# A change to a kernel

A Trainium2 kernel in Tile for eight cores. Each change is traced through the code before it is run; then its result is given, and at the end why.

## The inputs

The reference program's inputs, by name, type and shape, before any split over the cores:

~~~text
x: bfloat16 [8, 128, 48, 48]
L0_conv_Wq: bfloat16 [128, 160]
L0_conv_bq: bfloat16 [128]
L0_conv_Wk: bfloat16 [128, 160]
L0_conv_bk: bfloat16 [128]
L0_conv_Wv: bfloat16 [128, 160]
L0_conv_bv: bfloat16 [128]
L1_ffn_W: bfloat16 [128, 128]
L1_ffn_V: bfloat16 [128, 128]
L1_ffn_gamma: bfloat16 [128]
L1_ffn_beta: bfloat16 [128]
~~~

## The kernel

This version passes the check below.

~~~python
from contextlib import ExitStack
import numpy as np
import ml_dtypes
import concourse.bass as bass
import concourse.tile as tile
from concourse.libnrt import PhysicalAddress, get_dma_mask_from_physical, logical_to_physical_core_id
from concourse import mybir
F32 = mybir.dt.float32
BF16 = mybir.dt.bfloat16
AF = mybir.ActivationFunctionType
OP = mybir.AluOpType
N = 2304
NB = 18
G = 6
GN = 384
W = 6
DEN_MIN = 1e-30
DEN_MAX = 1e30
VPOW_MAX = 256.0
RESERVE = 8
TAIL1 = 6.0
TAILS = (8.5, 8.0, 6.0, 4.5, 6.0, 0.0, 0.0)
ZLAG = 2.0
AC = 0
AHEAD = 4
HOLD = ()
WXLAG = 1.2
LA = 4
SPIN = 8
PARTS = ((0, 288, 2, 1), (288, 576, 4, 2), (864, 624, 6, 2), (1488, 816, 6, 2))
def input_shard_spec():
    return {"x": (("core_a", "core_b", "hbm"), None, None, None)}
def _pos_table():
    d, side = 16, 48
    pe = np.array(
        [[p / np.power(10000.0, 2 * (j // 2) / d) for j in range(d)] if p != 0 else np.zeros(d) for p in range(side)]
    )
    pe[1:, 0::2] = np.sin(pe[1:, 0::2])
    pe[1:, 1::2] = np.cos(pe[1:, 1::2])
    t = pe.astype(np.float32).reshape(d, side)
    px = np.broadcast_to(t[:, :, None], (d, side, side))
    py = np.broadcast_to(t[:, None, :], (d, side, side))
    rows = np.zeros((128, N), np.float32)
    rows[0:32] = np.concatenate([px, py], axis=0).reshape(32, N)
    rows[32] = 1.0
    rows[64] = 1.0
    return rows
def scan_order():
    n = range(len(PARTS))
    cols = [nt // l for _, nt, l, _ in PARTS]
    act = [0.1415 + 0.000846 * c for c in cols]
    gap = [0.37 + 0.000513 * c for c in cols]
    due = [13.1 / N * sum(p[1] for p in PARTS[:i]) for i in n]
    left = [W + p[2] for p in PARTS]
    ready = [0.0] * len(PARTS)
    clock, turns = 0.0, []
    while any(left):
        live = [i for i in n if left[i]]
        first = min(max(ready[i], clock) for i in live)
        i = max(
            (i for i in live if max(ready[i], clock) <= first),
            key=lambda i: ready[i] + left[i] * (act[i] + gap[i]) - due[i],
        )
        clock = first + act[i]
        ready[i] = max(clock + gap[i], 1.25)
        left[i] -= 1
        turns.append(i)
    new = sorted(n, key=turns.index)
    return new + [i for k, i in enumerate(turns) if i in turns[:k]]
def kernel(tc, ins, outs):
    nc = tc.nc
    x = ins["x"]
    pe_dram = nc.inline_tensor(_pos_table().astype(ml_dtypes.bfloat16), name="pos_emb")
    gmat = np.kron(np.eye(32), np.full((4, 4), 0.25)).astype(np.float32)
    g_dram = nc.inline_tensor(gmat, name="gn_groups")
    with ExitStack() as st:
        cst = st.enter_context(tc.tile_pool(name="cst", bufs=1))
        big = st.enter_context(tc.tile_pool(name="big", bufs=1))
        wk = st.enter_context(tc.tile_pool(name="wk", bufs=2))
        ep = st.enter_context(tc.tile_pool(name="ep", bufs=10))
        ring = st.enter_context(tc.psum_pool(name="ring", bufs=2))
        early = ExitStack()
        p1 = early.enter_context(tc.psum_pool(name="p1", bufs=1))
        psum = {"s": p1}
        def aux_tile(shape, dtype, name):
            return ring.tile(shape, dtype, tag="acc", name=name)
        xs = big.tile([128, N], BF16, name="xs")
        xf = x.rearrange("b c h w -> (b c) (h w)")
        ident = cst.tile([128, 128], BF16, name="ident")
        wnat = cst.tile([128, 3, 160], BF16, name="wnat")
        w1n = cst.tile([128, 128], BF16, name="w1n")
        v1n = cst.tile([128, 128], BF16, name="v1n")
        gm = cst.tile([128, 128], F32, name="gm")
        pe = cst.tile([128, N], BF16, name="pe")
        col = cst.tile([128, 4], BF16, name="col")
        bvrow = cst.tile([1, 128], BF16, name="bvrow")
        nc.gpsimd.memset(ident[:], 0.0)
        nc.gpsimd.affine_select(
            out=ident[:], in_=ident[:], compare_op=OP.not_equal, fill=1.0, base=0, pattern=[[-1, 128]], channel_multiplier=1
        )
        for c0, c1 in ((0, 384), (384, 768), (768, 1536), (1536, N)):
            nc.sync.dma_start(out=xs[:, c0:c1], in_=xf[:, c0:c1])
        for i, n in enumerate(("q", "k", "v")):
            nc.sync.dma_start(out=wnat[:, i, :], in_=ins["L0_conv_W" + n][:, :])
        nc.sync.dma_start(out=gm[:], in_=g_dram[:, :])
        nc.sync.dma_start(out=pe[:], in_=pe_dram[:, :])
        nc.sync.dma_start(out=w1n[:], in_=ins["L1_ffn_W"][:, :])
        nc.sync.dma_start(out=v1n[:], in_=ins["L1_ffn_V"][:, :])
        nc.gpsimd.dma_start(out=bvrow[:], in_=ins["L0_conv_bv"].rearrange("(o p) -> o p", o=1))
        for i, n in enumerate(("L0_conv_bq", "L0_conv_bk", "L1_ffn_gamma", "L1_ffn_beta")):
            nc.gpsimd.dma_start(out=col[:, i : i + 1], in_=ins[n].rearrange("(p o) -> p o", o=1))
        dum = cst.tile([128, 512], BF16, name="dum")
        nc.vector.memset(dum[:], 0.0)
        def spin(n, width):
            pd = p1.tile([128, 512], F32, tag="acc1", bufs=2, name="pd")
            for _ in range(n):
                nc.tensor.matmul(pd[:, 0:width], lhsT=dum[:, 0:128], rhs=dum[:, 0:width], start=True, stop=True)
        vx = big.tile([128, NB, 129], BF16, name="vx")
        zx = big.tile([128, NB, 129], BF16, name="zx")
        mhalf = cst.tile([128, 4], F32, name="mhalf")
        nc.gpsimd.memset(mhalf[:], -0.5)
        m128 = cst.tile([128, 1], F32, name="m128")
        nc.gpsimd.memset(m128[:], -128.0)
        ones = cst.tile([128, 1], F32, name="ones")
        nc.gpsimd.memset(ones[:], 1.0)
        phalf = cst.tile([128, 1], F32, name="phalf")
        nc.gpsimd.memset(phalf[:], 0.5)
        tri = cst.tile([128, 128], BF16, name="tri")
        nc.gpsimd.memset(tri[:], 1.0)
        nc.gpsimd.affine_select(
            out=tri[:], in_=tri[:], compare_op=OP.is_ge, fill=0.0, base=0, pattern=[[1, 128]], channel_multiplier=-1
        )
        nc.gpsimd.memset(vx[:, :, 128:129], 1.0)
        nc.gpsimd.memset(zx[:, :, 128:129], 1.0)
        wp = cst.tile([128, 3, 128], BF16, name="wp")
        nc.vector.memset(wp[:], 0.0)
        st6 = cst.tile([128, 6, 6], F32, name="st6")
        for i in range(6):
            nc.vector.bn_stats(st6[:, i, :], xs[:, i * GN : (i + 1) * GN])
        mv = cst.tile([128, 2], F32, name="mv")
        nc.vector.bn_aggr(mv[:], st6[:].rearrange("p a b -> p (a b)"))
        nc.vector.scalar_tensor_tensor(
            out=mv[:, 1:2], in0=mv[:, 0:1], scalar=mv[:, 0:1], in1=mv[:, 1:2], op0=OP.mult, op1=OP.add
        )
        order = ExitStack()
        order.enter_context(tc.manual_schedule(engines={mybir.EngineType.PE}))
        xT = big.tile([128, NB, 128], BF16, name="xT")
        def x_transposes(b0):
            ptx = p1.tile([128, 2, 4, 128], BF16, tag="s", bufs=2, padded_shape=[128, 2, 8, 128], name="ptx")
            for j in range(6):
                nc.tensor.transpose(ptx[:, j // 3, j % 3, :], xs[:, (b0 + j) * 128 : (b0 + j + 1) * 128], ident[:])
            for h in range(2):
                nc.scalar.copy(xT[:, b0 + 3 * h : b0 + 3 * h + 3, :], ptx[:, h, 0:3, :])
        spin(5, 512)
        x_transposes(0)
        spin(1, 512)
        x_transposes(6)
        x_transposes(12)
        ptw = ring.tile([128, 8, 128], BF16, tag="acc", name="ptw")
        for i in range(3):
            nc.tensor.transpose(ptw[:, i, :], wnat[:, i, 0:128], ident[:])
            nc.tensor.transpose(ptw[0:32, 3 + i, :], wnat[:, i, 128:160], ident[:])
        wT = cst.tile([128, 3, 128], BF16, name="wT")
        nc.scalar.copy(wT[:], ptw[:, 0:3, :])
        nc.scalar.copy(wp[0:32, :, :], ptw[0:32, 3:6, :])
        w1T = cst.tile([128, 128], BF16, name="w1T")
        vhT = cst.tile([128, 128], BF16, name="vhT")
        def late_transposes():
            ptv = aux_tile([128, 2, 128], BF16, "ptv")
            nc.tensor.transpose(ptv[:, 0, :], w1n[:], ident[:])
            nc.tensor.transpose(ptv[:, 1, :], v1n[:], ident[:])
            nc.vector.tensor_copy(w1T[:], ptv[:, 0, :])
            nc.vector.tensor_scalar(out=vhT[:], in0=ptv[:, 1, :], scalar1=0.5, scalar2=None, op0=OP.mult)
        gp = ring.tile([128, 2], F32, tag="acc", name="gp")
        nc.tensor.matmul(gp[:], lhsT=gm[:], rhs=mv[:], start=True, stop=True)
        spin(7, 512)
        gs = cst.tile([128, 4], F32, name="gs")
        nc.vector.tensor_scalar(out=gs[:, 2:3], in0=gp[:, 0:1], scalar1=gp[:, 0:1], scalar2=None, op0=OP.mult)
        nc.vector.scalar_tensor_tensor(
            out=gs[:, 3:4], in0=gp[:, 1:2], scalar=1e-5, in1=gs[:, 2:3], op0=OP.add, op1=OP.subtract
        )
        nc.vector.tensor_copy(gs[:, 0:1], gp[:, 0:1])
        grs = cst.tile([128, 1], F32, name="grs")
        nc.gpsimd.tensor_tensor(out=grs[:], in0=gs[:, 3:4], in1=mhalf[:, 0:1], op=OP.pow)
        mhl = cst.tile([128, 2], BF16, name="mhl")
        nc.vector.tensor_copy(mhl[:, 0:1], gs[:, 0:1])
        nc.vector.tensor_sub(mhl[:, 1:2], gs[:, 0:1], mhl[:, 0:1])
        wS = cst.tile([128, 3, 128], BF16, name="wS")
        nc.vector.tensor_scalar(out=wS[:], in0=wT[:], scalar1=grs[:], scalar2=None, op0=OP.mult)
        bp = ring.tile([128, 512], F32, tag="acc", name="bp")
        for i in range(2):
            for h in range(2):
                nc.tensor.matmul(bp[:, i : i + 1], lhsT=wS[:, i, :], rhs=mhl[:, h : h + 1], start=h == 0, stop=h == 1)
        for h in range(2):
            nc.tensor.matmul(bp[0:1, 128:256], lhsT=mhl[:, h : h + 1], rhs=wS[:, 2, :], start=h == 0, stop=h == 1)
        bqk = cst.tile([128, 2], F32, name="bqk")
        nc.vector.tensor_sub(bqk[:], col[:, 0:2], bp[:, 0:2])
        bvr = cst.tile([1, 128], F32, name="bvr")
        nc.vector.tensor_sub(bvr[:], bvrow[:], bp[0:1, 128:256])
        nc.vector.tensor_copy(wp[32:33, 2, :], bvr[:])
        bvl = cst.tile([1, 128], BF16, name="bvl")
        nc.vector.tensor_copy(bvl[:], bvr[:])
        nc.vector.tensor_sub(wp[64:65, 2, :], bvr[:], bvl[:])
        hg = cst.tile([128, 1], F32, name="hg")
        hb0 = cst.tile([128, 1], F32, name="hb0")
        def scan_constants():
            ps = aux_tile([128, 1], F32, "vsum")
            nc.tensor.matmul(ps[:], lhsT=vhT[:], rhs=vx[:, 0, 128:129], start=True, stop=True)
            nc.scalar.mul(hg[:], col[:, 2:3], 0.5)
            nc.vector.tensor_scalar(
                out=hb0[:], in0=ps[:], scalar1=col[:, 3:4], scalar2=0.5, op0=OP.add, op1=OP.mult
            )
        qT = big.tile([128, N], BF16, name="qT")
        kT = big.tile([128, N], BF16, name="kT")
        def qkv(g):
            sl = slice(g * GN, (g + 1) * GN)
            ps = p1.tile([128, 2, 512], F32, tag="s", bufs=2, name="qk")
            pv = aux_tile([128, 512], F32, "pv")
            for i in range(2):
                nc.tensor.matmul(ps[:, i, 0:GN], lhsT=wS[:, i, :], rhs=xs[:, sl], start=True, stop=False)
            for j in range(3):
                bs = slice((3 * g + j) * 128, (3 * g + j + 1) * 128)
                o = pv[:, j * 128 : (j + 1) * 128]
                nc.tensor.matmul(
                    o, lhsT=xs[:, bs], rhs=wS[:, 2, :], start=j == 0, stop=False, skip_group_check=True
                )
            for i in range(2):
                nc.tensor.matmul(ps[:, i, 0:GN], lhsT=wp[:, i, :], rhs=pe[:, sl], start=False, stop=True)
            for j in range(3):
                bs = slice((3 * g + j) * 128, (3 * g + j + 1) * 128)
                o = pv[:, j * 128 : (j + 1) * 128]
                nc.tensor.matmul(
                    o, lhsT=pe[:, bs], rhs=wp[:, 2, :], start=False, stop=j == 2, skip_group_check=True
                )
            y = wk.tile([128, 3, GN], BF16, name="y")
            for i in range(2):
                nc.scalar.activation(y[:, i, :], ps[:, i, 0:GN], AF.Identity, bias=bqk[:, i : i + 1])
            nc.vector.tensor_copy(y[:, 2, :], pv[:, 0:GN])
            for i, dst in enumerate((qT, kT)):
                nc.vector.scalar_tensor_tensor(
                    out=dst[:, sl], in0=y[:, i, :], scalar=0.01, in1=y[:, i, :], op0=OP.mult, op1=OP.max
                )
            yv = y[:, 2, :].rearrange("p (a b) -> p a b", a=3)
            nc.vector.scalar_tensor_tensor(
                out=vx[:, 3 * g : 3 * g + 3, 0:128], in0=yv, scalar=0.01, in1=yv, op0=OP.mult, op1=OP.max
            )
        t1 = big.tile([128, NB, 128], F32, name="t1")
        zT = big.tile([128, N], BF16, name="zT")
        den1 = cst.tile([128, NB], F32, name="den1")
        den2 = cst.tile([128, NB], F32, name="den2")
        uT = big.tile([128, N], BF16, name="uT")
        t2T = big.tile([128, N], F32, name="t2T")
        stx = cst.tile([128, 43], F32, name="stx")
        good = cst.tile([128, 2 * NB + 1], F32, name="good")
        def check_low(den):
            lo = wk.tile([128, NB], F32, name="lo")
            nc.vector.tensor_scalar(out=lo[:], in0=den[:], scalar1=DEN_MIN, scalar2=None, op0=OP.is_ge)
            return lo
        def check_high(den, lo, c0):
            nc.vector.scalar_tensor_tensor(
                out=good[:, c0 : c0 + NB], in0=den[:], scalar=DEN_MAX, in1=lo[:], op0=OP.is_le, op1=OP.mult
            )
        def check_range(den, c0):
            check_high(den, check_low(den), c0)
        vpow = {}
        def check_v(k):
            pv = aux_tile([128, 128], F32, "pvv")
            src = v1n if k == 0 else vpow[k - 1]
            nc.tensor.matmul(pv[:], lhsT=src[:], rhs=src[:], start=True, stop=True)
            vpow[k] = cst.tile([128, 128], BF16 if k < 4 else F32, name=f"vpow{k}")
            nc.vector.tensor_copy(vpow[k][:], pv[:])
            if k == 4:
                nc.vector.tensor_mul(vpow[k][:], vpow[k][:], vpow[k][:])
                vs = cst.tile([128, 1], F32, name="vs")
                nc.vector.reduce_sum(vs[:], vpow[k][:], axis=mybir.AxisListType.X)
                nc.vector.tensor_scalar(
                    out=good[:, 2 * NB : 2 * NB + 1], in0=vs[:], scalar1=VPOW_MAX, scalar2=None, op0=OP.is_le
                )
        def softmax_residual(acc, den, dst, res, b0, nb, keep_den=True):
            rd = wk.tile([128, 3], F32, name="rd")
            nc.vector.reciprocal(rd[:, 0:nb], acc[:, 0:nb, 128])
            for j in range(nb):
                nc.vector.scalar_tensor_tensor(
                    out=dst[:, j, :], in0=acc[:, j, 0:128], scalar=rd[:, j : j + 1], in1=res[:, b0 + j, :],
                    op0=OP.mult, op1=OP.add,
                )
            if keep_den:
                nc.vector.tensor_copy(den[:, b0 : b0 + nb], acc[:, 0:nb, 128])
            if b0 + nb == NB and den is den1:
                check_range(den1, 0)
        def norm_stats(src, nb):
            s6 = wk.tile([128, 3, 6], F32, name="s6")
            mv3 = wk.tile([128, 3, 2], F32, name="mv3")
            for j in range(nb):
                nc.vector.bn_stats(s6[:, j, :], src[:, j, :])
            for j in range(nb):
                nc.vector.bn_aggr(mv3[:, j, :], s6[:, j, :])
            ve = wk.tile([128, 3], F32, name="ve")
            nc.vector.tensor_scalar_add(ve[:, 0:nb], mv3[:, 0:nb, 1], 1e-5)
            rs = wk.tile([128, 3], F32, name="rs")
            nc.gpsimd.tensor_tensor(out=rs[:, 0:nb], in0=ve[:, 0:nb], in1=mhalf[:, 0:nb], op=OP.pow)
            return mv3, rs
        def norm_apply(dst, src, nb, mv3, rs):
            for j in range(nb):
                nc.vector.tensor_scalar(
                    out=dst[:, j, 0:128], in0=src[:, j, :], scalar1=mv3[:, j, 0:1], scalar2=rs[:, j : j + 1],
                    op0=OP.subtract, op1=OP.mult,
                )
        def layer_norm(dst, src, nb, on_act=False):
            mv3, rs = norm_stats(src, nb)
            if not on_act:
                norm_apply(dst, src, nb, mv3, rs)
                return
            nm = wk.tile([128, 3], F32, name="nm")
            nc.vector.tensor_scalar(out=nm[:, 0:nb], in0=mv3[:, 0:nb, 0], scalar1=-1.0, scalar2=None, op0=OP.mult)
            nc.gpsimd.tensor_mul(nm[:, 0:nb], nm[:, 0:nb], rs[:, 0:nb])
            for j in range(nb):
                nc.scalar.activation(
                    dst[:, j, 0:128], src[:, j, :], AF.Identity, bias=nm[:, j : j + 1], scale=rs[:, j : j + 1]
                )
        def finish1(acc, b0, nb, gi):
            d = t1[:, b0 : b0 + nb, :]
            softmax_residual(acc, den1, d, xT, b0, nb)
            def norm():
                layer_norm(zx[:, b0 : b0 + nb, :], d, nb)
            if gi >= len(HOLD):
                norm()
            def tail():
                pt = aux_tile([128, 8, 128], BF16, "ptz")
                for j in range(nb):
                    nc.tensor.transpose(pt[:, j, :], zx[:, b0 + j, 0:128], ident[:])
                nc.vector.tensor_copy(
                    zT[:, b0 * 128 : (b0 + nb) * 128], pt[:, 0:nb, :].rearrange("p a b -> p (a b)")
                )
            return [tail] if gi >= len(HOLD) else [norm, tail]
        def tail_tile(gi, shape, dtype, name):
            if gi == 4:
                return p1.tile(shape, dtype, tag="s", bufs=2, name=name)
            return aux_tile(shape, dtype, name)
        last_accs = []
        def finish_last():
            order.enter_context(tc.manual_schedule(engines={mybir.EngineType.DVE, mybir.EngineType.Pool}))
            (a5, b5, n5, g5), (a6, b6, n6, g6) = last_accs
            small = {}
            for gi, nb in ((g5, n5), (g6, n6)):
                small[gi] = [
                    wk.tile([128, 3, 128], F32, name=f"t2h{gi}", bufs=1), wk.tile([128, 3], F32, name=f"rdh{gi}", bufs=1),
                    wk.tile([128, 3, 6], F32, name=f"s6h{gi}", bufs=1), wk.tile([128, 3, 2], F32, name=f"mvh{gi}", bufs=1),
                    wk.tile([128, 3], F32, name=f"veh{gi}", bufs=1), wk.tile([128, 3], F32, name=f"rsh{gi}", bufs=1),
                ]
            def recip(acc, b0, nb, gi):
                nc.vector.reciprocal(small[gi][1][:, 0:nb], acc[:, 0:nb, 128])
            def resid(acc, b0, nb, gi):
                for j in range(nb):
                    nc.vector.scalar_tensor_tensor(
                        out=small[gi][0][:, j, :], in0=acc[:, j, 0:128], scalar=small[gi][1][:, j : j + 1],
                        in1=t1[:, b0 + j, :], op0=OP.mult, op1=OP.add,
                    )
            def nstats(acc, b0, nb, gi):
                for j in range(nb):
                    nc.vector.bn_stats(small[gi][2][:, j, :], small[gi][0][:, j, :])
            def naggr(acc, b0, nb, gi):
                for j in range(nb):
                    nc.vector.bn_aggr(small[gi][3][:, j, :], small[gi][2][:, j, :])
            def nadd(acc, b0, nb, gi):
                nc.vector.tensor_scalar_add(small[gi][4][:, 0:nb], small[gi][3][:, 0:nb, 1], 1e-5)
                nc.gpsimd.tensor_tensor(
                    out=small[gi][5][:, 0:nb], in0=small[gi][4][:, 0:nb], in1=mhalf[:, 0:nb], op=OP.pow
                )
            A5, A6 = last_accs
            for f, a in (
                (recip, A5), (resid, A5), (nstats, A5), (naggr, A5), (recip, A6), (nadd, A5), (resid, A6),
                (nstats, A6), (naggr, A6), (nadd, A6),
            ):
                f(*a)
            for acc, b0, nb, gi in last_accs:
                nc.scalar.copy(den2[:, b0 : b0 + nb], acc[:, 0:nb, 128])
            held = [(acc, b0, nb, gi, small[gi][0], small[gi][3], small[gi][5]) for acc, b0, nb, gi in last_accs]
            us = []
            for acc, b0, nb, gi, t2, mv3, rs in held:
                u = wk.tile([128, 6, 128], BF16, name=f"uh{gi}", bufs=1)
                norm_apply(u, t2, nb, mv3, rs)
                us.append(u)
            lo = check_low(den2)
            for u, (acc, b0, nb, gi, t2, mv3, rs) in zip(us, held):
                nc.gpsimd.tensor_copy(u[:, 3 : 3 + nb, :], t2[:, 0:nb, :])
            wxs = []
            for k, (u, (acc, b0, nb, gi, t2, mv3, rs)) in enumerate(zip(us, held)):
                sl = slice(b0 * 128, (b0 + nb) * 128)
                if k == 0:
                    pt = p1.tile([128, 3, 128], BF16, tag="acc1", bufs=2, name="ptu")
                else:
                    pt = aux_tile([128, 8, 128], BF16, "ptu")
                for j in range(nb):
                    nc.tensor.transpose(pt[:, j, :], u[:, j, :], ident[:])
                ev = pt[:, 0:nb, :].rearrange("p a b -> p (a b)")
                if k == 0:
                    nc.scalar.copy(uT[:, sl], ev)
                else:
                    nc.vector.tensor_copy(uT[:, sl], ev)
            check_high(den2, lo, NB)
            for f in late_wx + late_stats:
                f()
            for f in late_stats:
                f()
            for k, (acc, b0, nb, gi, t2, mv3, rs) in enumerate(held):
                if k == 0:
                    wx = aux_tile([128, 512], F32, "wx")
                else:
                    wx = p1.tile([128, 512], F32, tag="s", bufs=2, name="wx")
                nc.tensor.matmul(
                    wx[:, 0 : nb * 128], lhsT=w1T[:], rhs=uT[:, b0 * 128 : (b0 + nb) * 128], start=True, stop=True
                )
                wxs.append(wx)
            for wx, (acc, b0, nb, gi, t2, mv3, rs) in zip(wxs, held):
                if wx is wxs[1]:
                    nc.vector.reduce_sum(stx[:, 42:43], good[:], axis=mybir.AxisListType.X)
                nc.vector.bn_stats(stx[:, gi * 6 : gi * 6 + 6], wx[:, 0 : nb * 128])
            pt = p1.tile([128, 8, 128], BF16, tag="s", bufs=2, name="ptt")
            n = 0
            for u, (acc, b0, nb, gi, t2, mv3, rs) in zip(us, held):
                for j in range(nb):
                    nc.tensor.transpose(pt[:, n, :], u[:, 3 + j, :], ident[:])
                    n += 1
            first = held[0][1]
            nc.scalar.activation(
                t2T[:, first * 128 : N], pt[:, 0:n, :].rearrange("p a b -> p (a b)"), AF.Identity, bias=phalf[:]
            )
        def finish2(acc, b0, nb, gi):
            if gi >= NG - 2:
                last_accs.append((acc, b0, nb, gi))
                return []
            t2 = wk.tile([128, 3, 128], F32, name="t2")
            softmax_residual(acc, den2, t2, t1, b0, nb)
            u = wk.tile([128, 6, 128], BF16, name="u")
            layer_norm(u[:, 0:nb, :], t2, nb, on_act=gi >= LA)
            nc.gpsimd.tensor_copy(u[:, 3 : 3 + nb, :], t2[:, 0:nb, :])
            sl = slice(b0 * 128, (b0 + nb) * 128)
            def tail_a():
                pt = tail_tile(gi, [128, 8, 128], BF16, "ptu")
                for j in range(nb):
                    nc.tensor.transpose(pt[:, j, :], u[:, j, :], ident[:])
                for j in range(nb):
                    nc.tensor.transpose(pt[:, 3 + j, :], u[:, 3 + j, :], ident[:])
                half = pt[:, 3 : 3 + nb, :].rearrange("p a b -> p (a b)")
                if gi >= AC:
                    nc.scalar.copy(uT[:, sl], pt[:, 0:nb, :].rearrange("p a b -> p (a b)"))
                else:
                    nc.vector.tensor_copy(uT[:, sl], pt[:, 0:nb, :].rearrange("p a b -> p (a b)"))
                if gi >= AC:
                    nc.scalar.activation(t2T[:, sl], half, AF.Identity, bias=phalf[:])
                else:
                    nc.vector.tensor_scalar(out=t2T[:, sl], in0=half, scalar1=0.5, scalar2=None, op0=OP.add)
            def tail_b():
                wx = tail_tile(gi, [128, 512], F32, "wx")
                nc.tensor.matmul(wx[:, 0 : nb * 128], lhsT=w1T[:], rhs=uT[:, sl], start=True, stop=True)
                def stats():
                    nc.vector.bn_stats(stx[:, gi * 6 : gi * 6 + 6], wx[:, 0 : nb * 128])
                if gi < 4:
                    stats()
                else:
                    late_stats.append(stats)
            if gi == 4:
                late_wx.append(tail_b)
                return [tail_a]
            return [tail_a, tail_b]
        inv = 1.0 / float(np.sqrt(128.0))
        groups2 = [(0, 3), (3, 3), (6, 3), (9, 3), (12, 3), (15, 2), (17, 1)]
        NG = len(groups2)
        NF = 1
        def unit(ph, gi, ms, nm, diag=False):
            b0, nb = (3 * gi, 3) if ph == 1 else groups2[gi]
            return (ph, b0, nb, gi, ms, nm, diag)
        now = [0.0]
        acc_of = {}
        mirror = {}
        NT = 5
        mir = early.enter_context(tc.tile_pool(name="mir", bufs=1))
        done = {}
        def scores(u):
            ph, b0, nb, gi, ms, nm, diag = u
            w = nb * 128
            per = {3: 1, 2: 2, 1: 3}[nb]
            s = p1.tile([128, 2, 512], F32, tag="s", bufs=2, name="s")
            e = ep.tile([128, 2, 512], BF16, name="e")
            lhs, rhs = (kT, qT) if ph == 1 else (zT, zT)
            if diag:
                pieces = [(ms[0], 0, 0, 384), (ms[1], 1, 0, 256), (ms[2], 1, 256, 128)]
            else:
                pieces = [(m, i // per, (i % per) * w, w) for i, m in enumerate(ms)]
            nbank = pieces[-1][1] + 1
            tot = max(p[2] + p[3] for p in pieces)
            plist = []
            for m, bank, off, width in pieces:
                n0 = b0 * 128 + w - width
                nc.tensor.matmul(
                    s[:, bank, off : off + width], lhsT=lhs[:, m * 128 : (m + 1) * 128], rhs=rhs[:, n0 : n0 + width],
                    start=True, stop=True,
                )
                now[0] += 0.000513 * width
                plist.append((m, bank, off, nb - width // 128))
            ev = e[:].rearrange("p a b -> p (a b)")[:, 0 : nbank * tot].rearrange("p (a b) -> p a b", a=nbank)
            if ph == 1:
                nc.scalar.activation(ev, s[:, 0:nbank, 0:tot], AF.Exp, scale=inv)
            else:
                nc.scalar.activation(ev, s[:, 0:nbank, 0:tot], AF.Exp, bias=m128[:])
            if diag:
                for m, bank, off, j0 in plist:
                    nc.gpsimd.tensor_mul(ev[:, bank, off : off + 128], ev[:, bank, off : off + 128], tri[:])
            turned = [i for i, m in enumerate(ms) if m >= b0 + nb] if ph == 2 and gi < NT else []
            if turned:
                eT = mir.tile([128, len(turned) * nb, 128], BF16, tag=f"mir{gi}_{ms[0]}", name="eT")
                nc.sync.dma_start_transpose(
                    out=eT[:], in_=e[:].rearrange("p a b -> p (a b)")[:, turned[0] * w : len(ms) * w]
                )
                for k, i in enumerate(turned):
                    for j in range(nb):
                        mirror[b0 + j, ms[i]] = eT[:, k * nb + j, :]
            return ev, plist
        def acc_tile(ph, gi):
            first = done.get((ph, gi), 0) == 0
            if first:
                if ph == 1 or gi >= NF:
                    acc_of[ph, gi] = p1.tile([128, 3, 129], F32, tag="acc1", bufs=2, name="acc")
                else:
                    acc_of[ph, gi] = ring.tile([128, 3, 129], F32, tag="acc", name="acc")
            return acc_of[ph, gi], first
        def pv(u, ev, plist):
            ph, b0, nb, gi, ms, nm, diag = u
            acc, first = acc_tile(ph, gi)
            done[ph, gi] = done.get((ph, gi), 0) + len(ms)
            last = done[ph, gi] == nm
            vals = vx if ph == 1 else zx
            n = 0
            tot = sum(nb - p[3] for p in plist)
            for m, bank, off, j0 in plist:
                for j in range(j0, nb):
                    c0 = off + (j - j0) * 128
                    n += 1
                    nc.tensor.matmul(
                        acc[:, j, :], lhsT=ev[:, bank, c0 : c0 + 128], rhs=vals[:, m, :],
                        start=(first and n == 1), stop=(last and n == tot), skip_group_check=True,
                    )
                    now[0] += 0.066
            if last:
                return (finish1 if ph == 1 else finish2)(acc, b0, nb, gi)
            return []
        def pv_mirror(gi, keys):
            b0, nb = groups2[gi]
            acc, first = acc_tile(2, gi)
            done[2, gi] = done.get((2, gi), 0) + len(keys)
            assert done[2, gi] < NB
            for m in keys:
                for j in range(nb):
                    nc.tensor.matmul(
                        acc[:, j, :], lhsT=mirror[m, b0 + j], rhs=zx[:, m, :],
                        start=first and m == keys[0] and j == 0, stop=False, skip_group_check=True,
                    )
                    now[0] += 0.066
        LAG = 2
        pend = []
        later = []
        late_stats = []
        late_wx = []
        phase2 = []
        zready = {}
        def flush(n):
            while len(pend) > n:
                later_ok = pend[0][0][-1] and len(pend) > 1 and pend[1][0][:4] == pend[0][0][:4]
                v = pend.pop(1 if later_ok else 0)
                tails = pv(*v)
                d = TAIL1 if v[0][0] == 1 else TAILS[v[0][3]]
                for i, f in enumerate(tails):
                    ph, gi = v[0][0], v[0][3]
                    hold = HOLD[gi] if ph == 1 and gi < len(HOLD) else 0.0
                    at = now[0] + hold + (0.0 if hold and i == 0 else d) + (WXLAG * i if ph == 2 else 0.0)
                    later.append((at, f, gi if ph == 1 and f is tails[-1] else None))
        def run_later():
            for item in [lt for lt in later if lt[0] <= now[0]]:
                later.remove(item)
                item[1]()
                if item[2] is not None:
                    zready[item[2]] = now[0] + ZLAG
        def emit(u):
            pend.append((u, *scores(u)))
            flush(LAG)
            run_later()
        fills = []
        for t in range(NB // 2):
            for j in range(NF):
                fills.append((max(2 * t + 1, 3 * j + 2) // 3, unit(2, j, [2 * t, 2 * t + 1], NB)))
        fills.sort(key=lambda f: f[0])
        def fill():
            for f in fills:
                if f[0] in zready and zready[f[0]] <= now[0]:
                    fills.remove(f)
                    emit(f[1])
                    return
        for g in range(AHEAD):
            qkv(g)
        for g in range(G):
            if g + AHEAD < G:
                qkv(g + AHEAD)
            ms = list(range(3 * g))
            chunks = [ms[i : i + 2] for i in range(0, len(ms), 2)]
            chunks.insert(max(len(chunks) - 1, 0), [3 * g, 3 * g + 1, 3 * g + 2])
            for c in chunks:
                emit(unit(1, g, c, 3 * g + 3, c[0] == 3 * g))
                if len(fills) > RESERVE:
                    fill()
            if g == 3:
                later.append((now[0] + 2.0, late_transposes, None))
        phase2.append(True)
        def unit_ready(u):
            return all(zready.get(g, 1 << 30) <= now[0] for g in {m // 3 for m in u[4]})
        def emit_ready(queue):
            for u in queue:
                if unit_ready(u):
                    queue.remove(u)
                    emit(u)
                    return u
            if pend:
                flush(len(pend) - 1)
            else:
                now[0] += 0.2
                run_later()
            return None
        def mirrored(gi, keys):
            if keys:
                pv_mirror(gi, keys)
                run_later()
        queue = [f[1] for f in fills]
        fills.clear()
        direct, stored = {}, {}
        for gi in range(NF, NG):
            b0, nb = groups2[gi]
            k0 = min(b0, 15)
            n = {3: 2, 2: 2, 1: 3}[nb]
            direct[gi] = [unit(2, gi, list(range(k, min(k + n, NB))), NB) for k in range(k0, NB, n)]
            stored[gi] = list(range(k0))
        later += [(now[0] + 4 + 3 * k, lambda k=k: check_v(k), None) for k in range(5)]
        later += [(now[0] + 18, scan_constants, None)]
        for gi in range(NF, 5):
            queue += direct[gi]
            n = len(direct[gi])
            left = list(stored[gi])
            tail = 6 if gi == 4 else 0
            while any(u[3] <= gi for u in queue):
                u = emit_ready(queue)
                if u is not None and u[3] == gi:
                    k = -(-max(len(left) - tail, 0) // n)
                    n -= 1
                    mirrored(gi, left[:k])
                    left = left[k:]
            if gi == 4:
                tailed = direct[5] + direct[6]
                for k, u in enumerate(tailed):
                    pend.append((u, *scores(u)))
                    mirrored(gi, left[2 * k : 2 * k + 2])
                    if len(pend) > 4:
                        flush(len(pend) - 1)
                mirrored(gi, left[2 * len(tailed) :])
                flush(len([p for p in pend if p[0][3] > 4]))
            elif left:
                mirrored(gi, left)
        for gi in (5, 6):
            half = len(stored[gi]) // 2
            mirrored(gi, stored[gi][:half])
            mirrored(gi, stored[gi][half:])
            flush(len([p for p in pend if p[0][3] > gi]))
        while later:
            now[0] += 0.2
            run_later()
        finish_last()
        early.close()
        sps = st.enter_context(tc.psum_pool(name="p3", bufs=2, reuse_waits="tile"))
        aps = ring
        fin = st.enter_context(tc.tile_pool(name="fin", bufs=1, reuse_waits="tile"))
        sta = fin.tile([128, 8, 43], F32, name="sta")
        with tc.collective(replica_groups=[list(range(8))], shared_outs=[sta[:]], sems=1) as cc:
            (recv,) = cc.sems
            inc = cc.remote_dma_broadcast_einops(
                sta[:], stx[:], remote_sem=recv, repeat="R p f -> S p R f"
            )
            cc.wait_inc(recv, inc, acquire=[sta[:]])
        ah = cst.tile([128, 1], F32, name="ah")
        hb = cst.tile([128, 1], F32, name="hb")
        def bn_constants(stats):
            bmv = cst.tile([128, 2], F32, name="bmv")
            nc.vector.bn_aggr(bmv[:], stats)
            ba = cst.tile([128, 8], F32, name="ba")
            nc.vector.tensor_scalar_add(ba[:, 5:6], bmv[:, 1:2], 1e-5)
            nc.gpsimd.tensor_tensor(out=ba[:, 0:1], in0=ba[:, 5:6], in1=mhalf[:, 0:1], op=OP.pow)
            nc.vector.scalar_tensor_tensor(
                out=ba[:, 2:3], in0=bmv[:, 0:1], scalar=-1.0, in1=hg[:], op0=OP.mult, op1=OP.mult
            )
            nc.vector.tensor_mul(ah[:], ba[:, 0:1], hg[:])
            nc.vector.scalar_tensor_tensor(
                out=hb[:], in0=ba[:, 2:3], scalar=ba[:, 0:1], in1=hb0[:], op0=OP.mult, op1=OP.add
            )
        bn_constants(sta[:, :, 0:42])
        w1s = cst.tile([128, 128], BF16, name="w1s")
        nc.vector.tensor_scalar(out=w1s[:], in0=w1n[:], scalar1=ah[:], scalar2=2.0, op0=OP.mult, op1=OP.mult)
        w1sT = cst.tile([128, 128], BF16, name="w1sT")
        tau, ot, uTv, t2v = [], [], [], []
        for i, (t0, nt, l, _) in enumerate(PARTS):
            tau.append(fin.tile([128, W + l, nt // l], BF16, name=f"tau{i}"))
            ot.append(fin.tile([128, nt], BF16, name=f"ot{i}"))
            uTv.append(uT[:].rearrange("p (c l) -> p l c", l=l))
            t2v.append(t2T[:].rearrange("p (c l) -> p l c", l=l))
        l0 = PARTS[0][2]
        for s in range(1 - W, 1):
            if s % l0 == 0:
                c = -s // l0
                nc.gpsimd.memset(tau[0][:, s + W - 1, c : c + 1], -1.0)
        def span(i, s):
            t0, nt, l, _ = PARTS[i]
            return max(0, -(s // l)) if t0 == 0 else 0, nt // l
        cur = {}
        def keep_warm(n):
            pd = aps.tile([128, 512], F32, tag="acc", name="warm")
            for _ in range(n):
                nc.tensor.matmul(pd[:], lhsT=dum[:, 0:128], rhs=dum[:], start=True, stop=True)
        def drive(i, s):
            t0, _, l, _ = PARTS[i]
            c0, c1 = span(i, s)
            if i < 3:
                p = sps.tile([128, 512], F32, tag=f"sc{i}", bufs=2, name="sc")
            else:
                p = aps.tile([128, 512], F32, tag="acc", name="sc")
            sh = t0 // l + s // l
            nc.tensor.matmul(
                p[:, 0 : c1 - c0], lhsT=(w1T if s == -W else w1sT)[:], rhs=uTv[i][:, s % l, c0 + sh : c1 + sh],
                start=True, stop=s == -W,
            )
            cur[i, s] = p
        def step(i, s):
            t0, nt, l, _ = PARTS[i]
            c0, c1 = span(i, s)
            if (i, s) not in cur:
                drive(i, s)
            p = cur.pop((i, s))
            if s == -W:
                nc.scalar.activation(tau[i][:, 0, c0:c1], p[:, 0 : c1 - c0], AF.Tanh, bias=hb[:], scale=ah[:])
                return
            nc.tensor.matmul(p[:, 0 : c1 - c0], lhsT=vhT[:], rhs=tau[i][:, s + W - 1, c0:c1], start=False, stop=True)
            nc.scalar.activation(tau[i][:, s + W, c0:c1], p[:, 0 : c1 - c0], AF.Tanh, bias=hb[:], scale=0.5)
            if s + 1 < l:
                drive(i, s + 1)
            if s >= 0:
                nc.vector.scalar_tensor_tensor(
                    out=ot[i][:].rearrange("p (c l) -> p l c", l=l)[:, s, :], in0=tau[i][:, s + W, :], scalar=0.5,
                    in1=t2v[i][:, s, t0 // l : t0 // l + nt // l], op0=OP.mult, op1=OP.add,
                )
        np_ = len(PARTS)
        for i in range(np_):
            drive(i, -W)
        keep_warm(SPIN)
        turns = scan_order()
        for k, i in enumerate(turns):
            step(i, turns[:k].count(i) - W)
            if k == np_ - 1:
                pt = aps.tile([128, 128], BF16, tag="acc", name="ptw1")
                nc.tensor.transpose(pt[:], w1s[:], ident[:])
                nc.vector.tensor_copy(w1sT[:], pt[:])
        order.close()
        pieces = []
        for i, (t0, nt, l, n) in enumerate(PARTS):
            w = nt // n
            pieces += [(i, k * w, w, t0 + k * w) for k in range(n)]
        NP = len(pieces)
        every = [fin.tile([128, 7, w], BF16, name=f"every{p}") for p, (_, _, w, _) in enumerate(pieces)]
        of = outs[0].rearrange("b c h w -> c b (h w)")
        def emit_output():
            with tc.collective(replica_groups=[list(range(8))], shared_outs=[e[:] for e in every], sems=NP + 1) as cc:
                for arm in tc.SwitchCoreId([mybir.EngineType.Pool, mybir.EngineType.SP], n=128):
                    rank = arm.logical % 8
                    if rank:
                        dst = logical_to_physical_core_id(arm.logical - rank, arm.node_id_4)
                        pa = PhysicalAddress.from_phys(dst, node_id=arm.node_id_4)
                        for p in range(NP):
                            cc.remote_dma(
                                every[p][:, rank - 1, :], ot[pieces[p][0]][:, pieces[p][1] : pieces[p][1] + pieces[p][2]],
                                remote_sem=cc.sems[p], pid=pa.pnc, routing_id=pa.rid,
                                dma_engine_mask=get_dma_mask_from_physical(arm.pa.phys, dst),
                            )
                        cc.wait_inc(
                            cc.sems[NP], bin(get_dma_mask_from_physical(dst, arm.pa.phys)).count("1"),
                            acquire=[e[:] for e in every],
                        )
                    else:
                        cc.wait_entry_barrier(synchronizes=[e[:] for e in every])
                        total = 0
                        for r in range(1, 8):
                            src = logical_to_physical_core_id(arm.logical + r, arm.node_id_4)
                            total += bin(get_dma_mask_from_physical(src, arm.pa.phys)).count("1")
                        own = [0]
                        def store_own(upto):
                            while own[0] < min(upto, np_):
                                t0, nt = PARTS[own[0]][:2]
                                nc.sync.dma_start(out=of[:, 0, t0 : t0 + nt], in_=ot[own[0]][:])
                                own[0] += 1
                        for p, (i, o, w, tok) in enumerate(pieces):
                            store_own(i + 2 if i < 2 else i + 1)
                            cc.wait_inc(cc.sems[p], total, acquire=[every[p][:]])
                            nc.sync.dma_start(out=of[:, 1:8, tok : tok + w], in_=every[p][:])
                        for r in range(1, 8):
                            to = logical_to_physical_core_id(arm.logical + r, arm.node_id_4)
                            pa = PhysicalAddress.from_phys(to, node_id=arm.node_id_4)
                            cc.remote_sem_update(
                                cc.sems[NP], pid=pa.pnc, routing_id=pa.rid,
                                dma_engine_mask=get_dma_mask_from_physical(arm.pa.phys, to),
                                release_for_reading=[e[:] for e in every],
                            )
        emit_output()
        tc.no_sync_barrier()
        pg = aps.tile([1, 8], F32, tag="acc", name="pg")
        nc.tensor.matmul(pg[:], lhsT=ones[:], rhs=sta[:, :, 42], start=True, stop=True)
        gsum = cst.tile([1, 1], F32, name="gsum")
        nc.vector.reduce_sum(gsum[:], pg[:], axis=mybir.AxisListType.X)
        bad = cst.tile([1, 1], mybir.dt.int32, name="bad")
        nc.vector.tensor_scalar(
            out=bad[:], in0=gsum[:], scalar1=float(8 * 128 * (2 * NB + 1)) - 0.5, scalar2=None, op0=OP.is_lt
        )
        flag = nc.values_load(bad[0:1, 0:1], min_val=0, max_val=1)
        def exact_attention(ph):
            for b in range(NB):
                lhs, rhs, vals, res = (qT, kT, vx, xT) if ph == 1 else (zT, zT, zx, t1)
                for k in range(0, N, 512):
                    w = min(512, N - k)
                    p = aps.tile([128, 512], F32, tag="acc", name="xs")
                    nc.tensor.matmul(
                        p[:, 0:w], lhsT=lhs[:, b * 128 : (b + 1) * 128], rhs=rhs[:, k : k + w], start=True, stop=True
                    )
                    nc.scalar.activation(srow[:, k : k + w], p[:, 0:w], AF.Identity, scale=inv if ph == 1 else 1.0)
                if ph == 1:
                    nc.vector.tensor_scalar(
                        out=msk[:], in0=rel[:], scalar1=float(128 * b), scalar2=None, op0=OP.is_le
                    )
                    nc.vector.tensor_mul(srow[:], srow[:], msk[:])
                    nc.vector.tensor_scalar(
                        out=pen[:], in0=msk[:], scalar1=-1.0, scalar2=10000.0, op0=OP.add, op1=OP.mult
                    )
                    nc.vector.tensor_add(srow[:], srow[:], pen[:])
                mx = wk.tile([128, 2], F32, name="mx")
                nc.vector.reduce_max(mx[:, 0:1], srow[:], axis=mybir.AxisListType.X)
                nc.vector.tensor_scalar(out=mx[:, 1:2], in0=mx[:, 0:1], scalar1=-1.0, scalar2=None, op0=OP.mult)
                nc.scalar.activation(srow[:], srow[:], AF.Exp, bias=mx[:, 1:2])
                dn = wk.tile([128, 2], F32, name="dn")
                nc.vector.reduce_sum(dn[:, 0:1], srow[:], axis=mybir.AxisListType.X)
                nc.vector.reciprocal(dn[:, 1:2], dn[:, 0:1])
                if ph == 1:
                    nc.vector.tensor_mul(erow[:], srow[:], msk[:])
                else:
                    nc.vector.tensor_copy(erow[:], srow[:])
                for k in range(0, NB, 6):
                    pt = aps.tile([128, 8, 128], BF16, tag="acc", name="xpt")
                    for m in range(6):
                        nc.tensor.transpose(pt[:, m, :], erow[:, (k + m) * 128 : (k + m + 1) * 128], ident[:])
                    nc.vector.tensor_copy(eT[:, k : k + 6, :], pt[:, 0:6, :])
                acc = aps.tile([128, 128], F32, tag="acc", name="xacc")
                for m in range(NB):
                    nc.tensor.matmul(
                        acc[:], lhsT=eT[:, m, :], rhs=vals[:, m, 0:128], start=m == 0, stop=m == NB - 1
                    )
                t2 = wk.tile([128, 3, 128], F32, name="t2")
                d = t1[:, b : b + 1, :] if ph == 1 else t2[:, 0:1, :]
                nc.vector.scalar_tensor_tensor(
                    out=d[:, 0, :], in0=acc[:], scalar=dn[:, 1:2], in1=res[:, b, :], op0=OP.mult, op1=OP.add
                )
                u = wk.tile([128, 6, 128], BF16, name="u")
                layer_norm(u[:, 0:1, :], d, 1)
                if ph == 1:
                    nc.vector.tensor_copy(zx[:, b, 0:128], u[:, 0, :])
                else:
                    nc.vector.tensor_copy(u[:, 1, :], d[:, 0, :])
                pt = aps.tile([128, 8, 128], BF16, tag="acc", name="xpu")
                sl = slice(b * 128, (b + 1) * 128)
                nc.tensor.transpose(pt[:, 0, :], u[:, 0, :], ident[:])
                if ph == 2:
                    nc.tensor.transpose(pt[:, 1, :], u[:, 1, :], ident[:])
                    nc.vector.tensor_scalar(
                        out=t2T[:, sl], in0=pt[:, 1, :], scalar1=0.5, scalar2=None, op0=OP.add
                    )
                nc.vector.tensor_copy((zT if ph == 1 else uT)[:, sl], pt[:, 0, :])
        with tc.If(flag != 0):
            rel = fin.tile([128, N], F32, name="rel")
            srow = fin.tile([128, N], F32, name="srow")
            msk = fin.tile([128, N], BF16, name="msk")
            pen = fin.tile([128, N], BF16, name="pen")
            erow = fin.tile([128, N], BF16, name="erow")
            eT = fin.tile([128, NB, 128], BF16, name="eT")
            nc.gpsimd.iota(
                rel[:], pattern=[[1, N]], base=0, channel_multiplier=-1, allow_small_or_imprecise_dtypes=True
            )
            exact_attention(1)
            exact_attention(2)
            st2 = cst.tile([128, 6, 6], F32, name="st2")
            pre = fin.tile([128, N], F32, name="pre")
            for g in range(G):
                wx = aps.tile([128, 512], F32, tag="acc", name="xwx")
                nc.tensor.matmul(wx[:, 0:GN], lhsT=w1T[:], rhs=uT[:, g * GN : (g + 1) * GN], start=True, stop=True)
                nc.vector.bn_stats(st2[:, g, :], wx[:, 0:GN])
                nc.scalar.copy(pre[:, g * GN : (g + 1) * GN], wx[:, 0:GN])
            sta2 = fin.tile([128, 8, 36], F32, name="sta2")
            with tc.collective(replica_groups=[list(range(8))], shared_outs=[sta2[:], *(e[:] for e in every)], sems=1) as cc:
                (recv,) = cc.sems
                inc = cc.remote_dma_broadcast_einops(
                    sta2[:], st2[:].rearrange("p a b -> p (a b)"), remote_sem=recv, repeat="R p f -> S p R f"
                )
                cc.wait_inc(recv, inc, acquire=[sta2[:]])
            bn_constants(sta2[:].rearrange("p a b -> p (a b)"))
            nc.scalar.activation(pre[:], pre[:], AF.Identity, bias=hb[:], scale=ah[:])
            SEG = 48
            tl = cst.tile([128, SEG + 1], BF16, name="tl")
            nc.vector.memset(tl[:, 0:1], -1.0)
            pseg = cst.tile([128, SEG], F32, name="pseg")
            for q, (t0, nt, _, _) in enumerate(PARTS):
                with tc.For_i(0, nt, SEG) as i:
                    nc.vector.tensor_copy(pseg[:], pre[:, bass.ds(i + t0, SEG)])
                    for j in range(SEG):
                        p = aps.tile([128, 1], F32, tag="acc", name="xp")
                        nc.tensor.matmul(p[:], lhsT=vhT[:], rhs=tl[:, j : j + 1], start=True, stop=True)
                        nc.scalar.activation(
                            tl[:, j + 1 : j + 2], p[:], AF.Tanh, bias=pseg[:, j : j + 1], scale=0.5
                        )
                    nc.vector.scalar_tensor_tensor(
                        out=ot[q][:, bass.ds(i, SEG)], in0=tl[:, 1 : SEG + 1], scalar=0.5,
                        in1=t2T[:, bass.ds(i + t0, SEG)], op0=OP.mult, op1=OP.add,
                    )
                    nc.vector.tensor_copy(tl[:, 0:1], tl[:, SEG : SEG + 1])
            emit_output()
~~~

## The check

Each version is built for the chip and then run in the instruction-level simulator with its race detector on. The run must end, and the outputs must be finite and agree with the reference within bounds. A version can fail by a data race, a semaphore race, a deadlock, NaN or inf, wrong values, a read of memory that it has not written, or a refusal by the build. The simulator fills memory that was never written with NaN and refuses most reads of bytes that still belong to an earlier tile. Tile gives a tile its slot at its first write; tiles of one tag take their slots in the order in which the code first writes them, while other ready work may be reordered; a deadlock over slots is found when the kernel is built. The race detector takes semaphore waits and drains, with what follows from them, as order. Queue order serves between TensorE's matmuls and transposes, except in the row-tile case below; on another engine it does not order a compute instruction's write after an earlier compute instruction's read, whatever the distance. It also counts as data races, when nothing orders them, two engines on one PSUM bank and 32-partition quadrant, reads included; two matmuls from different row tiles of one tiling mode into one bank and quadrant; and two Pool instructions in which different Q7 cores both read or both write the same 16 partitions, the cores being counted from each operand's start partition. A wait on an engine's compute instruction covers its earlier compute instructions. Most reads of SBUF or PSUM bytes last written under another tensor's name are refused, padding included.

## Change 1, to the kernel above

~~~diff
--- before.py
+++ after.py
@@ -241,9 +241,9 @@
                     out=dst[:, sl], in0=y[:, i, :], scalar=0.01, in1=y[:, i, :], op0=OP.mult, op1=OP.max
                 )
             yv = y[:, 2, :].rearrange("p (a b) -> p a b", a=3)
-            nc.vector.scalar_tensor_tensor(
-                out=vx[:, 3 * g : 3 * g + 3, 0:128], in0=yv, scalar=0.01, in1=yv, op0=OP.mult, op1=OP.max
-            )
+            low = wk.tile([128, 3, 128], BF16, name="low")
+            nc.gpsimd.tensor_scalar(out=low[:], in0=yv, scalar1=0.01, scalar2=None, op0=OP.mult)
+            nc.gpsimd.tensor_tensor(out=vx[:, 3 * g : 3 * g + 3, 0:128], in0=yv, in1=low[:], op=OP.max)
         t1 = big.tile([128, NB, 128], F32, name="t1")
         zT = big.tile([128, N], BF16, name="zT")
         den1 = cst.tile([128, NB], F32, name="den1")
~~~

### Trace

1. The diff has one hunk, in `qkv(g)`. The single VectorE `scalar_tensor_tensor` that wrote `vx[:, 3g:3g+3, 0:128]` goes away. In its place come a new tile `low` ([128, 3, 128] BF16, pool `wk`, tag `low`, bufs=2), a Pool `tensor_scalar` writing `low` from `yv`, and a Pool `tensor_tensor` with `max` writing `vx` from `yv` and `low`. No PSUM bank or hand-made semaphore is touched.

2. Operands. `yv = y[:, 2, :].rearrange("p (a b) -> p a b", a=3)` is SBUF, BF16, [128, 3, 128]; `y` comes from `wk`. `low` is SBUF with the same shape. The output slice has row step 129 elements, and block 3g starts at 3g·129·2 = 774g bytes, a multiple of 2, which is BF16's element size. No operand is in PSUM, so the rule that GpSimd cannot touch PSUM is kept. `tensor_scalar` and `tensor_tensor` are elementwise forms; Pool already runs `tensor_tensor` with `OP.pow`, `tensor_mul` and `tensor_copy` here. Is `mult` with an immediate, or `max`, foreign to Pool? The Trainium skill's GPSIMD page names elementwise add, mul and max as work GPSIMD can do, only slower than VectorE. This closes as legal.

3. Values. Before, the product 0.01·y stayed fp32 inside one instruction, then max, then BF16 rounding. Now the product is rounded to BF16 in `low`. For y>0 the result is y. For y<0 it is round(0.01y), the same single rounding, since max of two BF16 values is exact. The values are identical.

4. Data order at g=0. `nc.vector.tensor_copy(y[:, 2, :], pv[:, 0:GN])` writes on VectorE; Pool reads `yv`. Tile tracks that RAW and places a semaphore. `low` is then written by Pool and read by Pool. Both start at partition 0 and span 128, so core k reads what core k wrote; Tile tracks the same-engine dependency as well. Could two Pool instructions clash by different cores writing the same 16 partitions? Every operand starts at partition 0, so no.

5. Slot reuse. `y` and `low` have two slots each. At g=2, `y` takes the slot of g=0; its release depends on all accessors, now including two Pool reads. `low` at g=2 waits for the `max` of g=0, earlier on Pool. Does that form a cycle? The Pool reads wait only on VectorE's `y` copy, which waits on `pv` matmuls and the `y` slot. The middle trip g=3 and last trip g=5 have the same chain, backward only.

6. Manual schedule. `order.enter_context(tc.manual_schedule(engines={mybir.EngineType.PE}))` is active, so only PE keeps code order at this point. DVE and Pool join in `finish_last`, long after g=5. PE's first `pv` for phase 1 comes after `qkv(0..3)`; for group 4, `qkv(4)` precedes `emit` of group 0. PE waits on `vx`, which needs Pool. Pool's other phase-1 work is the `tri` multiply on `ev` after Exp, and `rs` pow; neither must precede the `vx` writes of an earlier g on PE's own order. If Pool takes a `tri` multiply first, that needs only scores already issued on PE. No cycle appears.

7. Readers of `vx`. Column 128 comes from `nc.gpsimd.memset(vx[:, :, 128:129], 1.0)`, disjoint from 0:128. Phase-1 `pv` reads `vals[:, m, :]`, m up to 3g+2, written by `qkv(m//3)`, traced before. `scan_constants` reads only column 128. `exact_attention` reads `vals[:, m, 0:128]` much later. All RAW edges are to Pool now, still tracked on the same tile.

8. Does the Pool/VectorE port sharing matter to correctness? The Trainium skill's SBUF page describes an exclusive lock whose loser blocks until the other ends; that costs time only. Both inputs of `max` start at partition 0, so quadrants agree as well.

9. Space. `low` adds 3·128·2 = 768 bytes per slot, 1536 bytes per partition over two. The largest standing tiles are about: `xs`, `pe`, `qT`, `kT`, `zT`, `uT`, `xT` at 4608 each = 32256; `vx`, `zx` at 4644 each = 9288; `t1`, `t2T` at 9216 each = 18432; `e` ten slots at 2048 = 20480. The `mir` tiles and `fin` tiles (`rel`, `srow`, `pre` 9216 each, `msk`, `pen`, `erow`, `eT` 4608 each, `every`, `tau`, `ot`) add more. `every` is seven times 2304·2 = 32256; `mir` closes with `early`, before `fin` opens. `fin` is about 27648 + 18432 + 32256 + `tau`, `ot` and small tiles, near 100 KiB; with the former it is near 180 KiB, plus small constants and `wk`. That stays under about 208 KiB by far more than 1.5 KiB.

10. Weighing. The riskiest new access is the Pool `max` reading `low` and writing `vx` ahead of PE's reads; Tile's tracked edges on `low`, `y` and `vx` close it, and `in1=low[:]` follows the full write of `low`. The forecast is that the version passes, perhaps slower on Pool, with a small remainder for a build refusal.

Verdict before the run: it passes the check (chance of passing: 90 in 100).

### Result

The version was refused by the build.

~~~text
AssertionError: tensor_tensor on nc.gpsimd: max with in0 dt.bfloat16, in1 dt.bfloat16 and out dt.bfloat16 has no Pool-engine datapath: with a floating-point out the Pool engine runs only pow, or add, subtract and mult on floating-point inputs (neuron-cc: NCC_IBIR766 "the Pool engine only supports pow/add/subtract/mult for float TensorTensor", or NCC_IXCG966 / NCC_IXCG083 when in0 is a 32- or 64-bit integer); use nc.vector.tensor_tensor
~~~

## Trying a fix

The message refuses a Pool `tensor_tensor` whose op is `max` and whose in0, in1 and out are all bfloat16: with a floating-point out, Pool runs only pow, or add, subtract and mult. Of the change's two Pool lines, that is the second: `yv`, `low` and `vx` are all BF16, with `op=OP.max`. Step 2 of the trace closed this as legal, although the kernel's other Pool `tensor_tensor` and `tensor_mul` calls use only pow and mult. One repair is to supply the maximum on an engine that has it in `tensor_tensor`, while the product stays on Pool in `low`. VectorE is the engine that the message names, and the `scalar_tensor_tensor` before the change took a `max` there on the same operand types. No other printed Pool instruction uses `max`, so one line is enough.

~~~diff
--- before.py
+++ after.py
@@ -244,5 +244,5 @@
             low = wk.tile([128, 3, 128], BF16, name="low")
             nc.gpsimd.tensor_scalar(out=low[:], in0=yv, scalar1=0.01, scalar2=None, op0=OP.mult)
-            nc.gpsimd.tensor_tensor(out=vx[:, 3 * g : 3 * g + 3, 0:128], in0=yv, in1=low[:], op=OP.max)
+            nc.vector.tensor_tensor(out=vx[:, 3 * g : 3 * g + 3, 0:128], in0=yv, in1=low[:], op=OP.max)
         t1 = big.tile([128, NB, 128], F32, name="t1")
         zT = big.tile([128, N], BF16, name="zT")
~~~

The only Pool `max` is gone; the product is a Pool `mult`. The new edge runs from Pool's write of `low` to VectorE's read, and a third `low` waits for the first one's read; Tile tracks both, and no cycle appears. The two inputs start at partition 0. Tiles and padding add up to about 207,800 bytes per partition, `low` included, under about 212,800. A refusal of the Pool `tensor_scalar`, hidden so far, is the main remaining risk, and a small one. Chance of passing: 91 in 100.

The patched version passed the check.

The build accepts both remaining lines, the Pool `mult` into `low` and the VectorE `max`, and the check passes; the patched version was not run on a chip. The patch cures the fault for the check. It gives up half of the move: VectorE still issues one instruction per `qkv(g)` for `vx`, and it now waits for Pool's `low`, a wait that VectorE did not have before the change.

## Why change 1 failed

The case is decided by a rule of the build about operation and dtype on Pool, which the message itself states; no schedule or data is involved. Before the change the `max` was `op1` of a VectorE `scalar_tensor_tensor`, which this rule does not concern. The run agrees: with the two-tensor maximum on VectorE and the multiplication left on Pool, the build goes through.

On a chip. The build refuses this version, so no program exists and nothing reaches a chip.

The trace in hindsight. Step 2 went wrong. It closed legality with "The Trainium skill's GPSIMD page names elementwise add, mul and max as work GPSIMD can do, only slower than VectorE." That page's engine-selection row says to use VectorE and not GPSIMD for elementwise add/mul/max; it is advice on which engine to choose, and no promise that each operation is accepted in each instruction and dtype. Step 2 also took `OP.pow`, `tensor_mul` and `tensor_copy` as precedent for `OP.max`. The absence of any two-tensor Pool `max` in the passing kernel was a warning, though only knowledge of the builder's rule settles it.

Step 3's "The values are identical" stands: for negative y the product is rounded to BF16 once in either version, and the max with y changes nothing. Step 9's "near 180 KiB" leaves out the small constants and `wk`, as the step says; with them and padding the forecast of the try counts about 207,800 bytes, close to 203 KiB, which leaves about 5 KiB. The conclusion that the tiles fit holds, and the patched version was built with `low` in place.

Step 10 built on step 2: it called the Pool `max` risky mainly for the order of its data, left a build refusal a small remainder, and its forecast of a pass failed on the operation itself.

To carry over. When an elementwise operation moves from VectorE to a Pool `tensor_tensor` with floating-point output, check the ALU operation itself: the message allows only pow there, or add, subtract and mult on floating-point inputs.
